# A change to a kernel

A Trainium2 kernel in Tile. Each change is traced through the code before it is run; then its result is given, and at the end why.

## The kernel

This version passes the check below.

~~~python
from contextlib import ExitStack, nullcontext
import concourse.bass as bass
import concourse.tile as tile
from concourse import mybir
from concourse._compat import with_exitstack
from concourse.masks import make_identity
F32 = mybir.dt.float32
I32 = mybir.dt.int32
AF = mybir.ActivationFunctionType
ALU = mybir.AluOpType
AX = mybir.AxisListType
PSUM = bass.MemoryType.PSUM
DRAM = bass.MemoryType.DRAM
P = 128
D = 512
DC = D // P
T = 512
TT = T // P
CTX = 8192
BLK = 512
NBLK = CTX // BLK
SPT = 4
NT = NBLK // SPT
NCHUNK = (CTX + T) // P
HD = 64
NPAIR = 4
NL = 8
DFF = 2048
NF = DFF // P
GS = 16
NG = T // GS
NES = 64
SCALE = HD**-0.5
C_GX, C_BX, C_GL, C_BL = 0, 4, 8, 12
C_BQ, C_BK, C_BV = 16, 48, 80
C_BF1 = 112
C_EB = C_BF1 + NL * NF
C_S1, C_B1, C_S2, C_B2 = (C_EB + NES // 2 + i * NL * DC for i in range(4))
NCOL = C_B2 + NL * DC
R_BO, R_S1, R_B1, R_BF2, R_S2, R_B2 = range(6)
K_MASK, K_GM, K_TIE, K_PICK = 0, 512, 520, 536
NSQ = NES * (P // GS) // P
NC = K_PICK
NK = NC + NSQ * P
@with_exitstack
def perceiver_kernel(
    ctx: ExitStack, tc: tile.TileContext, x, cx, wq_x, wkv_x, wo_x, wq, wk, wv, wo, wf1, wf2,
    ctrl, f1, f2, cols, rows, consts, trig, out,
):
    nc = tc.nc
    def pool(name, bufs, space=None, stack=ctx, **kw):
        if space is not None:
            kw["space"] = space
        return stack.enter_context(tc.tile_pool(name=name, bufs=bufs, **kw))
    cpool = pool("const", 1)
    res = pool("res", 1)
    small = pool("small", 4)
    BIGW = DC * 512
    def big_tile(p, name):
        return p.tile([P, BIGW], F32, tag="big", name=name)
    ident = cpool.tile([P, P], F32, name="ident")
    make_identity(nc, ident)
    x_sb = res.tile([P, TT, D], F32, name="x_sb")
    col = cpool.tile([P, NCOL], F32, name="col")
    def stt(eng, out, a, c, b, op0, op1):
        if eng is nc.vector:
            return eng.scalar_tensor_tensor(out, a, c, b, op0, op1)
        eng.tensor_scalar(out, a, c, None, op0)
        return eng.tensor_tensor(out, out, b, op1)
    latest = [None]
    def rsqrt_of(var, n, eps, eng=nc.vector):
        ve = small.tile([P, n], F32, tag=f"ve{n}", name="ve")
        eng.tensor_scalar(ve, var, eps, None, ALU.add)
        vh = small.tile([P, n], F32, tag=f"vh{n}", name="vh")
        eng.tensor_scalar(vh, ve, -0.5, None, ALU.mult)
        yg = small.tile([P, n], I32, tag=f"yg{n}", name="yg")
        eng.tensor_scalar(yg, ve.bitcast(I32), -0.5, float(0x5F3759DF), ALU.mult, ALU.add)
        y = yg.bitcast(F32)
        for _ in range(3):
            t = small.tile([P, n], F32, tag=f"nt{n}", name="nt")
            if n == 1:
                stt(eng, t, y, y, vh, ALU.mult, ALU.mult)
            else:
                eng.tensor_tensor(t, y, y, ALU.mult)
                eng.tensor_tensor(t, t, vh, ALU.mult)
            y2 = small.tile([P, n], F32, tag=f"ny{n}", name="ny")
            latest[0] = stt(eng, y2, t, 1.5, y, ALU.add, ALU.mult)
            y = y2
        return y
    def moments(src, n):
        mv = small.tile([P, n, 2], F32, tag=f"mv{n}", name="mv")
        for i in range(n):
            st = small.tile([P, 6], F32, tag="st", name="st")
            nc.vector.bn_stats(st, src[:, i, :])
            nc.vector.bn_aggr(mv[:, i, :], st)
        return mv
    def normalize(dst, src, n, eps, roots=None):
        mv, r = roots or (moments(src, n), None)
        if r is None:
            r = rsqrt_of(mv[:, :, 1], n, eps)
        for i in range(n):
            last = nc.vector.tensor_scalar(
                dst[:, i, :], src[:, i, :], mv[:, i, 0:1], r[:, i : i + 1], ALU.subtract, ALU.mult
            )
        return last
    def weights(p, src, name, queue=nc.sync):
        w = big_tile(p, name)[:, : DC * 512].rearrange("p (c f) -> p c f", c=DC)
        queue.dma_start(out=w, in_=src.rearrange("(c p) f -> p c f", p=P))
        return w
    xa = ExitStack()
    wpool = pool("x_w", 1, stack=xa)
    tmp = pool("x_tmp", 1, stack=xa)
    xnp = pool("x_feat", 4, stack=xa)
    cbp = pool("x_rows", 4, stack=xa)
    xpool = pool("xattn", 1, stack=xa)
    kvp = pool("x_kv", 27, stack=xa)
    sp = pool("x_s", 18, stack=xa)
    ps_s = pool("ps_s", 5, PSUM, stack=xa)
    ps_m = pool("ps_m", 1, PSUM, stack=xa)
    ps_o = pool("ps_o", 1, PSUM, stack=xa)
    xa.enter_context(tc.manual_schedule(engines={nc.tensor.engine}))
    def rows_tile(name):
        return cbp.tile([P, D], F32, tag="rows", name=name)
    def kv_tile(name):
        return kvp.tile([P, BLK], F32, tag="kv", name=name)
    def bank(name, shape=None):
        return ps_s.tile(shape or [P, BLK], F32, tag="s", name=name)
    loaded = [None]
    def load_rows(tiles, src, engines=(nc.sync,)):
        for t, dst in enumerate(tiles):
            loaded[0] = engines[t % len(engines)].dma_start(out=dst, in_=src[t * P : (t + 1) * P, :])
    mvs, roots = {}, {}
    behind, copied, newest = [None, None], [None], [None, None]
    def queued(behind_of):
        return tc.issue_after(behind_of[0].ins) if behind_of[0] else nullcontext()
    def moments_of(b, t):
        if t == 0:
            mvs[b] = small.tile([P, TT, 2], F32, tag="mvx", name="mvx")
        st = small.tile([P, 6], F32, tag="st", name="st")
        with queued(behind):
            nc.vector.bn_stats(st, rows_of[b][t])
            nc.vector.bn_aggr(mvs[b][:, t, :], st)
    def roots_of(b):
        eng = nc.gpsimd if b > 2 else nc.vector
        with queued(behind):
            r = rsqrt_of(mvs[b][:, :, 1], TT, 1e-5, eng)
        n = small.tile([P, TT], F32, tag="nmr", name="nmr")
        stt(eng, n, mvs[b][:, :, 0], -1.0, r, ALU.mult, ALU.mult)
        roots[b] = r, n
    def centre(b, t):
        src = rows_of[b][t]
        r, n = roots[b]
        if b == 1 and t % 2:
            nc.vector.tensor_scalar(src, src, r[:, t : t + 1], n[:, t : t + 1], ALU.mult, ALU.add)
            return
        with queued(copied):
            nc.scalar.activation(src, src, AF.Identity, bias=n[:, t : t + 1], scale=r[:, t : t + 1])
    def normalizing(b):
        yield from ((1 + t // 2, moments_of, b, t) for t in range(TT))
        yield (3, roots_of, b)
        yield from ((6 + t // 2, centre, b, t) for t in range(TT))
    wkv = wpool.tile([P, 2, DC, D], F32, tag="wkv", name="wkv")
    ones = cpool.tile([P, HD], F32, name="ones")
    nc.gpsimd.memset(ones, 1.0)
    qT = xpool.tile([P, NPAIR, T], F32, tag="qT", name="qT")
    oT = [xpool.tile([P, 2, T], F32, tag=f"oT{p}", name=f"oT{p}") for p in range(2)]
    oT += [x_sb[:, 2 * i : 2 * i + 2, :] for i in range(2)]
    H2 = HD // 2
    k_sb, v_sb, xT, part, rows_of, trigs = {}, {}, {}, {}, {}, {}
    def transpose_rows(b, dc, gcol, bcol):
        tiles = rows_of[b]
        pt = bank("pt")
        for t in range(TT):
            nc.tensor.transpose(pt[:, t * P : (t + 1) * P], tiles[t][:, dc * P : (dc + 1) * P], ident)
        xT[b, dc] = xnp.tile([P, BLK], F32, tag="xn", name="xn")
        scale, shift = (col[:, c + dc : c + dc + 1] for c in (gcol, bcol))
        if b == 1 and dc % 2:
            nc.vector.tensor_scalar(xT[b, dc], pt, scale, shift, ALU.mult, ALU.add)
        else:
            nc.scalar.activation(xT[b, dc], pt, AF.Identity, bias=shift, scale=scale)
    def keys_of(b, j):
        pk = bank("pk")
        for dc in range(DC):
            nc.tensor.matmul(
                pk, wkv[:, 0, dc, j * P : (j + 1) * P], xT[b, dc], start=(dc == 0), stop=(dc == DC - 1)
            )
        half = j % 2
        if half == 0:
            for c in ("cos0", "sin0", "sin1", "cos1"):
                part[c] = tmp.tile([P, BLK], F32, tag=c, name=c)
        if b == 0:
            nc.scalar.copy(part["cos" + str(half)], pk)
        else:
            for i, c in enumerate(("cos", "sin")):
                nc.vector.tensor_tensor(part[c + str(half)], pk, trigs[b][:, i, :], ALU.mult)
        if half == 0:
            return
        lo, hi = part["cos0"], part["cos1"]
        if b:
            nc.gpsimd.tensor_tensor(lo, lo, part["sin1"], ALU.subtract)
            nc.gpsimd.tensor_tensor(hi, hi, part["sin0"], ALU.add)
        for p in (j - 1, j):
            k_sb[b, p] = kv_tile(f"k{b}_{p}")
            for h in range(2):
                src = slice((p % 2 * 2 + h) * H2, (p % 2 * 2 + h + 1) * H2)
                for i, half_of in enumerate((lo, hi)):
                    o = h * HD + i * H2
                    nc.sync.dma_start(out=k_sb[b, p][o : o + H2, :], in_=half_of[src, :])
    def values_of(b, t):
        pv = bank("pv")
        for dc in range(DC):
            nc.tensor.matmul(
                pv, xT[b, dc][:, t * P : (t + 1) * P], wkv[:, 1, dc, :], start=(dc == 0), stop=(dc == DC - 1)
            )
        for p in range(NPAIR):
            if t == 0:
                v_sb[b, p] = kv_tile(f"v{b}_{p}")
            nc.scalar.copy(v_sb[b, p][:, t * P : (t + 1) * P], pv[:, p * P : (p + 1) * P])
    wo_last, x_last = [], []
    def fetch_block(b):
        rows_of[b] = [rows_tile(f"cb{t}") for t in range(TT)]
        load_rows(
            rows_of[b], cx[(b - 1) * BLK : b * BLK, :], (nc.sync, nc.scalar) if b == 1 else (nc.sync,)
        )
        if b == 1:
            with tc.issue_after(loaded[0].ins):
                nc.scalar.dma_start(out=col, in_=cols)
            fetch_weights(0)
        trigs[b] = xpool.tile([P, 2, BLK], F32, tag="trig", name="tg", bufs=1)
        nc.sync.dma_start(out=trigs[b], in_=trig[:, b - 1])
    def normalize_block(b):
        for _, f, *a in normalizing(b):
            f(*a)
    def fetch_last():
        wo_last.extend(rows_tile(f"wo{p}") for p in range(NPAIR))
        load_rows(wo_last, wo_x)
    def fetch_weights(i):
        nc.sync.dma_start(out=wkv[:, i], in_=wkv_x[:, i * D : (i + 1) * D].rearrange("(c p) f -> p c f", p=P))
    fetch_block(1)
    rows_of[0] = [kv_tile(f"lat{t}") for t in range(TT)]
    load_rows(rows_of[0], x)
    fetch_weights(1)
    wqx = [kv_tile(f"wqx{c}") for c in range(DC)]
    load_rows(wqx, wq_x)
    normalize_block(1)
    for dc in range(DC):
        transpose_rows(1, dc, C_GX, C_BX)
    for j in range(DC):
        keys_of(1, j)
        if j == 1:
            for t in range(2):
                values_of(1, t)
    fetch_block(2)
    normalize_block(0)
    normalize_block(0)
    for t in range(2, TT):
        values_of(1, t)
    for dc in range(DC):
        transpose_rows(0, dc, C_GL, C_BL)
    for p in range(NPAIR):
        pk = bank("pq")
        for dc in range(DC):
            nc.tensor.matmul(
                pk, wqx[dc][:, p * P : (p + 1) * P], xT[0, dc], start=(dc == 0), stop=(dc == DC - 1)
            )
        nc.vector.tensor_scalar(qT[:, p, :], pk, SCALE, None, ALU.mult)
    for j in range(DC):
        keys_of(0, j)
        values_of(0, j)
    normalize_block(2)
    STEP = 3.25
    units, met, k = [], [0] * NPAIR, 0
    while min(met) < NCHUNK:
        p = k % NPAIR
        upto = min(NCHUNK, int(3 + STEP * k)) if k else 4
        if upto > met[p]:
            units.append((p, met[p], upto))
            met[p] = upto
        k += 1
    size = [c1 - c0 for p, c0, c1 in units]
    last_of = {p: max(u for u in range(len(units)) if units[u][0] == p) for p in range(NPAIR)}
    steps = [(u, i) for u, n in enumerate(size) for i in range(n)]
    end = [(sum(size[: u + 1]) - 1) // 2 for u in range(len(units))]
    todo = {}
    def at(s, f, *a):
        todo.setdefault(s, []).append((f, a))
    for b in range(2, NBLK + 1):
        begin, gap = 8 * (b - 2), 1 if b < NBLK else 2
        for dc in range(DC):
            if dc == 2 and b > 2:
                at(begin, values_of, b - 1, TT - 1)
            at(begin, transpose_rows, b, dc, C_GX, C_BX)
        at(begin, *((fetch_block, b + 1) if b < NBLK else (fetch_last,)))
        pieces = *((keys_of, j) for j in range(2)), (values_of, 0), *((keys_of, j) for j in (2, 3)), (values_of, 1), (values_of, 2)
        for j, (f, i) in enumerate(pieces, 1):
            at(begin + j * gap, f, b, i)
        for e, f, *a in normalizing(b + 1) if b < NBLK else ():
            at(begin + e, f, *a)
    at(begin + 8 * gap, values_of, NBLK, TT - 1)
    pieced = set(todo)
    scores, mx, mrow, alpha, mbc, es, po = {}, {}, {}, {}, {}, {}, {}
    def score(u, i):
        p, c0, c1 = units[u]
        b, o = divmod((c0 + i) * P, BLK)
        pc = [ps_s.tile([P, T], F32, tag="s", name="pc") for h in range(2)]
        for h in range(2):
            hs = slice(h * HD, (h + 1) * HD)
            nc.tensor.matmul(pc[h], k_sb[b, p][hs, o : o + P], qT[hs, p, :], start=True, stop=True)
        sc = scores[u, i] = sp.tile([P, 2, T], F32, tag="s", name="sc")
        for h in range(2):
            copied[0] = nc.scalar.copy(sc[:, h, :], pc[h])
            if i == 1:
                if h == 0:
                    mx[u] = xpool.tile([P, 2, T], F32, tag="mx", name="mx")
                behind[0] = nc.vector.tensor_tensor(mx[u][:, h, :], pc[h], scores[u, 0][:, h, :], ALU.max)
            elif i:
                behind[0] = nc.vector.tensor_tensor(mx[u][:, h, :], pc[h], mx[u][:, h, :], ALU.max)
    def maxima(u):
        p = units[u][0]
        new = small.tile([P, 2 * TT], F32, tag="mrow", name="mrow", bufs=8)
        for h in range(2):
            pt = bank("pmx", [P, TT, P])
            for qc in range(TT):
                nc.tensor.transpose(pt[:, qc, :], mx[u][:, h, qc * P : (qc + 1) * P], ident)
            hs = slice(h * TT, (h + 1) * TT)
            if p in mrow:
                nc.vector.tensor_reduce(pt[:, 0, :TT], pt, AX.X, ALU.max)
                newest[1] = nc.vector.tensor_tensor(new[:, hs], pt[:, 0, :TT], mrow[p][:, hs], ALU.max)
            else:
                nc.vector.tensor_reduce(new[:, hs], pt, AX.X, ALU.max)
        if p in mrow:
            a = alpha[u] = small.tile([P, 2 * TT], F32, tag="alpha", name="alpha", bufs=4)
            nc.gpsimd.tensor_tensor(a, mrow[p], new, ALU.subtract)
            nc.scalar.activation(a, a, AF.Exp)
        mrow[p] = new
    def maxima_rows(u):
        mbc[u] = ps_m.tile([P, 2, T], F32, tag="m", name="mbc")
        m = mrow[units[u][0]]
        for c in range(2 * TT):
            h, qc = divmod(c, TT)
            nc.tensor.transpose(
                mbc[u][:, h, qc * P : (qc + 1) * P], m[:, c : c + 1].to_broadcast([P, P]), ident
            )
    def shrink(u):
        p = units[u][0]
        pa = bank("pa")
        for qc in range(TT):
            for h in range(2):
                c = h * TT + qc
                nc.tensor.matmul(
                    pa[h * HD : (h + 1) * HD, qc * P : (qc + 1) * P],
                    alpha[u][:, c : c + 1].to_broadcast([P, HD]), ident,
                    start=True, stop=True,
                )
        nc.vector.tensor_tensor(
            oT[p], oT[p], pa.unsqueeze(1).to_broadcast([P, 2, T]), ALU.mult
        )
    def exponentials(u, i, late=False):
        sc = scores[u, i]
        with tc.issue_after((newest if late else behind)[1].ins):
            nc.vector.tensor_tensor(sc, sc, mbc[u], ALU.subtract)
        nc.scalar.activation(sc, sc, AF.Exp)
        if u in direct:
            return
        if i == 1:
            es[u] = (
                xpool.tile([P, 2, T], F32, tag="es", name="es") if u % 2 or units[u][2] < NCHUNK else
                xpool.tile([P, 2, BLK], F32, tag="trig", name="es", bufs=1)
            )
            nc.gpsimd.tensor_tensor(es[u], scores[u, 0], sc, ALU.add)
        elif i:
            nc.gpsimd.tensor_tensor(es[u], es[u], sc, ALU.add)
    def weigh(u, i):
        p, c0, c1 = units[u]
        b, t = divmod(c0 + i, TT)
        if i == 0:
            po[u] = bank("po") if u == len(size) - 2 else ps_o.tile([P, T], F32, tag="o", name="po")
            if u in direct:
                pds[u] = bank("pd")
        for h in range(2):
            nc.tensor.matmul(
                po[u][h * HD : (h + 1) * HD, :],
                v_sb[b, p][:, t * P + h * HD : t * P + (h + 1) * HD],
                scores[u, i][:, h, :], start=(i == 0), stop=(i == c1 - c0 - 1),
            )
        for h in range(2) if u in direct else ():
            nc.tensor.matmul(
                pds[u][h * HD : (h + 1) * HD, :], ones, scores[u, i][:, h, :],
                start=(i == 0), stop=(i == c1 - c0 - 1),
            )
        if i == c1 - c0 - 1:
            gather(oT[p][:, 0, :], po[u], u)
    outT, pds, recip, pcs = {}, {}, {}, []
    direct = {len(size) - 1}
    finals = sorted(range(NPAIR), key=lambda p: last_of[p])
    def project(ps, tiles):
        for t in tiles:
            if ps[0] == finals[0]:
                pcs.append(bank("pc") if t == TT - 1 else ps_s.tile([P, D], F32, tag="s", name="pc"))
            for p in ps:
                nc.tensor.matmul(
                    pcs[t], outT[p][:, t * P : (t + 1) * P], wo_last[p],
                    start=(p == finals[0]), stop=(p == finals[-1]),
                )
    def gather(dst, src, u):
        if u in alpha:
            nc.vector.tensor_tensor(dst, src, dst, ALU.add)
        else:
            nc.scalar.copy(dst, src)
    def sums(u):
        p = units[u][0]
        pd = pds[u] if u in direct else bank("pd")
        for h in range(2) if u not in direct else ():
            nc.tensor.matmul(pd[h * HD : (h + 1) * HD, :], ones, es[u][:, h, :], start=True, stop=True)
        gather(oT[p][:, 1, :], pd, u)
    def sums_by_query(u):
        p = units[u][0]
        pt = bank("psr", [P, TT, P])
        for qc in range(TT):
            nc.tensor.transpose(pt[:, qc, :], oT[p][:, 1, qc * P : (qc + 1) * P], ident)
        recip[p] = small.tile([P, TT, 2], F32, tag="recip", name="recip", bufs=2)
        nc.vector.reciprocal(recip[p], pt[:, :, 0:P:HD])
    def ones_over(u):
        p = units[u][0]
        pb = bank("pb")
        for qc in range(TT):
            for h in range(2):
                nc.tensor.matmul(
                    pb[h * HD : (h + 1) * HD, qc * P : (qc + 1) * P],
                    recip[p][:, qc, h : h + 1].to_broadcast([P, HD]), ident,
                    start=True, stop=True,
                )
        outT[p] = kv_tile(f"out{p}")
        nc.vector.tensor_tensor(outT[p], oT[p][:, 0, :], pb, ALU.mult)
    late_maxima, late_exponentials, late_weigh = (
        (lambda u: maxima(u)), (lambda u, i: exponentials(u, i, True)), (lambda u, i: weigh(u, i))
    )
    last = -1
    for u, n in enumerate(size):
        at(end[u], maxima if end[u] in pieced else late_maxima, u)
        at(end[u] + 1, maxima_rows, u)
        if units[u][1]:
            at(end[u] + 2, shrink, u)
        span = size[u + 1] if u + 1 < len(size) else n
        first = last + 1 if u + 2 < len(size) else 0
        for i in range(n):
            d = end[u] + 1 + i * span // n // 2
            at(d, late_exponentials if d in end[-3:] else exponentials, u, i)
            last = max(d + 1, first)
            at(last, late_weigh if u == len(size) - 2 and last == end[-1] else weigh, u, i)
        at(last, sums, u)
        if u == last_of[units[u][0]] and u + 1 < len(size):
            at(last + 1, sums_by_query, u)
            at(last + 2, ones_over, u)
    rank = {maxima_rows: 0, maxima: 2, exponentials: 3, shrink: 4, ones_over: 4, weigh: 5, sums: 6, late_weigh: 6.5, late_maxima: 7, late_exponentials: 8}
    for d in range(max(todo) + 1):
        behind[1] = behind[0]
        for s in steps[2 * d : 2 * d + 2]:
            score(*s)
        for f, a in sorted(todo.get(d, []), key=lambda e: rank.get(e[0], 1)):
            f(*a)
    x_last.extend(kv_tile(f"xl{t}") for t in range(TT))
    load_rows(x_last, x)
    sums_by_query(len(size) - 1)
    project(finals[:3], (0,))
    ones_over(len(size) - 1)
    rooted = {}
    for t in range(TT):
        project(finals[3:] if t == 0 else finals, (t,))
        with tc.issue_after(latest[0].ins) if t else nullcontext():
            nc.vector.tensor_tensor(x_sb[:, t, :], pcs[t], x_last[t], ALU.add)
        if t == 0:
            mv = moments(x_sb[:, :1], 1)
            rooted[0] = mv, rsqrt_of(mv[:, :, 1], 1, 1e-5)
    xa.close()
    big = pool("big", 2 * NT, reuse_waits="tile")
    def layer_weights(l):
        w = [weights(big, m[l], f"{n}{l}") for m, n in ((wk, "wk"), (wq, "wq"), (wv, "wv"), (wo, "wo"))]
        w.append([weights(big, wf1[l][:, i * 512 : (i + 1) * 512], f"w1_{l}_{i}") for i in range(4)])
        w.append([weights(big, wf2[l][i * 512 : (i + 1) * 512, :], f"w2_{l}_{i}") for i in range(4)])
        return w
    first = layer_weights(0)
    fc_ = pool("f_c", 1)
    w_c = fc_.tile([P, DC, NES], F32, name="w_c")
    nc.sync.dma_start(out=w_c, in_=ctrl.rearrange("(c p) e -> p c e", p=P))
    cst = fc_.tile([P, NC], F32, name="cst")
    nc.sync.dma_start(out=cst, in_=consts[:, :NC])
    pick = fc_.tile([NES, NSQ, P], F32, name="pick")
    nc.sync.dma_start(
        out=pick, in_=consts[:NES, K_PICK : K_PICK + NSQ * P].rearrange("s (q r) -> s q r", q=NSQ)
    )
    perm = fc_.tile([NES, T], F32, name="perm")
    def transpose_into(dst, src, t, space, tag):
        pt = space.tile([P, DC, P], F32, tag=tag, name="pt")
        for dc in range(DC):
            nc.tensor.transpose(pt[:, dc, :], src[:, dc * P : (dc + 1) * P], ident)
        nc.scalar.copy(dst[:, :, t * P : (t + 1) * P], pt)
    with ExitStack() as s_:
        mm = pool("ps_mm", 5, PSUM, stack=s_)
        acc = pool("ps_acc", 3, PSUM, stack=s_)
        cpl = pool("s_cur", 2, stack=s_)
        rpool = pool("s_rows", 1, stack=s_)
        gpool = pool("s_g", 4, stack=s_)
        hpool = pool("s_h", NF, stack=s_)
        e_ = ExitStack()
        qkv = pool("s_qkv", 2, stack=e_, side="right")
        fea = pool("s_fea", 4, stack=e_, side="right")
        H = T // 2
        EARLY = 5
        ncol = rpool.tile([P, C_BV - C_BQ], F32, name="ncol")
        nc.vector.tensor_scalar(ncol, col[:, C_BQ:C_BV], -1.0, None, ALU.mult)
        def elu1(ps, c, e, accum=None):
            n = ps.shape[-1]
            m = qkv.tile([P, n], F32, tag=f"m{n}", name="m")
            nc.scalar.activation(m, ps, AF.Relu, bias=ncol[:, c - C_BQ : c - C_BQ + 1], scale=-1.0)
            r = qkv.tile([P, n], F32, tag=f"r{n}", name="r")
            nc.scalar.activation(r, ps, AF.Relu, bias=col[:, c : c + 1])
            nc.scalar.activation(m, m, AF.Exp, scale=-1.0)
            nc.vector.scalar_tensor_tensor(m, m, -1.0, r, ALU.add, ALU.add)
            if accum is None:
                nc.vector.tensor_scalar(e, m, 1.0, None, ALU.add)
            else:
                nc.vector.tensor_scalar(e, m, 1.0, None, ALU.add, ALU.add, accum_out=accum)
        def feature(ps, w, c0, xT, t0=0, n=T):
            for dc in range(DC):
                nc.tensor.matmul(
                    ps[:, t0 : t0 + n], w[:, dc, c0 : c0 + P], xT[:, dc, t0 : t0 + n],
                    start=(dc == 0), stop=(dc == DC - 1),
                )
        def features(chunks, xT, turns, done):
            held = [(mm.tile([P, T], F32, tag="mm", name="ps"), *c) for c in chunks[:EARLY]]
            def tile_of(t, chunks_):
                for i in chunks_:
                    ps, w, c0 = held[i]
                    feature(ps, w, c0, xT, t * P, P)
                    if t % 2:
                        done(i, ps, (t - 1) * P, H)
            def half(t0, chunks_):
                for i in chunks_:
                    ps, w, c0 = held[i]
                    feature(ps, w, c0, xT, t0, H)
                    done(i, ps, t0, H)
            if 1 in turns:
                tile_of(0, (0, 1))
                turns[1]()
                tile_of(0, (2,))
                tile_of(1, (0, 1, 2))
            else:
                half(0, (0, 1, 2))
            half(0, (3,))
            turns[2]()
            half(0, (4,))
            turns[3]()
            tile_of(2, (0, 1))
            tile_of(3, (0, 1))
            half(H, (2, 3, 4))
            for i, (w, c0) in enumerate(chunks[EARLY:], EARLY):
                ps = mm.tile([P, T], F32, tag="mm", name="ps")
                feature(ps, w, c0, xT)
                done(i, ps, 0, T)
        def finish(ps, old, bias, t, eng):
            g = gpool.tile([P, D], F32, tag="g", name="g")
            nc.vector.tensor_tensor(g, ps, bias, ALU.add)
            nc.scalar.activation(g, g, AF.Gelu_apprx_tanh)
            nc.vector.tensor_tensor(g, g, old[:, t, :], ALU.add)
            mv = small.tile([P, 1, 2], F32, tag="mv1", name="mv")
            st = small.tile([P, 6], F32, tag="st", name="st")
            nc.vector.bn_stats(st, g)
            nc.vector.bn_aggr(mv[:, 0, :], st)
            r = rsqrt_of(mv[:, :, 1], 1, 1e-6)
            if eng is None:
                return g, mv[:, 0, 0:1], r
            if eng is nc.vector:
                last = nc.vector.tensor_scalar(g, g, mv[:, 0, 0:1], r, ALU.subtract, ALU.mult)
            else:
                n = small.tile([P, 1], F32, tag="nmr1", name="nmr")
                last = nc.vector.scalar_tensor_tensor(n, mv[:, 0, 0:1], -1.0, r, ALU.mult, ALU.mult)
                nc.scalar.activation(g, g, AF.Identity, bias=n, scale=r)
            return g, last
        def affine(dst, g, scale, shift):
            nc.vector.tensor_tensor(dst, g, scale, ALU.mult)
            nc.vector.tensor_tensor(dst, dst, shift, ALU.add)
        def turn(dst, g, t, c_scale, c_shift):
            pt = acc.tile([P, DC, P], F32, tag="acc", name="pt")
            for dc in range(DC):
                nc.tensor.transpose(pt[:, dc, :], g[:, dc * P : (dc + 1) * P], ident)
            for dc in range(DC):
                nc.scalar.activation(
                    dst[:, dc, t * P : (t + 1) * P], pt[:, dc, :], AF.Identity,
                    bias=col[:, c_shift + dc : c_shift + dc + 1], scale=col[:, c_scale + dc : c_scale + dc + 1],
                )
        def returned(t, chunks, pf=None):
            pf = acc.tile([P, D], F32, tag="acc", name="pf") if pf is None else pf
            for fc in chunks:
                nc.tensor.matmul(
                    pf, hT[fc][:, t * P : (t + 1) * P], w_2[fc // 4][:, fc % 4, :],
                    start=(fc == 0), stop=(fc == NF - 1),
                )
            return pf
        cur = cpl.tile([P, TT, D], F32, tag="cur", name="cur0")
        curT = cpl.tile([P, DC, T], F32, tag="curT", name="curT0")
        last = None
        for t in range(TT):
            with tc.issue_after(last.ins) if t else nullcontext():
                last = normalize(cur[:, t : t + 1], x_sb[:, t : t + 1], 1, 1e-5, rooted.get(t))
        s_.enter_context(tc.manual_schedule(engines={nc.tensor.engine}))
        transpose_into(curT, cur[:, 0, :], 0, acc, "acc")
        turns = {t: lambda dst=curT, src=cur[:, t, :], t=t: transpose_into(dst, src, t, acc, "acc") for t in (1, 2, 3)}
        for l in range(NL):
            w_k, w_q, w_v, w_o, w_1, w_2 = layer_weights(l) if l else first
            row = []
            for i in range(6):
                rt = rpool.tile([P, D], F32, tag="row", name=f"row{l}_{i}", bufs=9)
                nc.scalar.dma_start(out=rt, in_=rows[l, i].partition_broadcast(P))
                row.append(rt)
            kf, ksum, qf, y, vt = {}, {}, {}, {}, {}
            def taken(i, ps, t0, n):
                ac = i % DC
                ts = slice(t0, t0 + n)
                ps = ps[:, ts]
                if i < DC:
                    if t0 == 0:
                        kf[ac] = fea.tile([P, T], F32, tag="k", name="kf")
                        ksum[ac] = small.tile([P, 3], F32, tag="ksum", name="ksum", bufs=6)
                    k = ksum[ac]
                    elu1(ps, C_BK + l * DC + ac, kf[ac][:, ts], k[:, t0 // H : t0 // H + 1])
                    if t0:
                        nc.vector.tensor_tensor(k[:, 2:3], k[:, 0:1], k[:, 1:2], ALU.add)
                elif i < 2 * DC:
                    if t0 == 0:
                        qf[ac] = fea.tile([P, T], F32, tag="q", name="qf", bufs=2)
                    elu1(ps, C_BQ + l * DC + ac, qf[ac][:, ts])
                    if t0 + n == T:
                        y[ac] = fea.tile([P, T], F32, tag="y", name="y")
                        nc.vector.tensor_scalar(y[ac], qf[ac], ksum[ac][:, 2:3], 1e-6, ALU.mult, ALU.add)
                        nc.vector.reciprocal(y[ac], y[ac])
                        nc.gpsimd.tensor_tensor(y[ac], qf[ac], y[ac], ALU.mult)
                else:
                    c = C_BV + l * DC + ac
                    kvs = small.tile([P, 1], F32, tag="kvs", name="kvs")
                    nc.vector.scalar_tensor_tensor(
                        kf[ac], ps, col[:, c : c + 1], kf[ac], ALU.add, ALU.mult, accum_out=kvs
                    )
                    nc.vector.tensor_scalar(y[ac], y[ac], kvs, None, ALU.mult)
                    vt[ac] = y[ac]
            chunks = [(w, ac * P) for w in (w_k, w_q, w_v) for ac in range(DC)]
            features(chunks, curT, turns, taken)
            mid = cpl.tile([P, TT, D], F32, tag="cur", name="mid")
            midT = cpl.tile([P, DC, T], F32, tag="curT", name="midT")
            c1, c2 = (C_S1 + l * DC, C_B1 + l * DC), (C_S2 + l * DC, C_B2 + l * DC)
            gs = {}
            for t in range(TT):
                po = acc.tile([P, D], F32, tag="acc", name=f"po_{l}_{t}")
                for ac in range(DC):
                    if t == TT - 1 and ac == 2:
                        turn(midT, gs[0], 0, *c1)
                    nc.tensor.matmul(
                        po, vt[ac][:, t * P : (t + 1) * P], w_o[:, ac, :], start=(ac == 0), stop=(ac == DC - 1)
                    )
                gs[t], last = finish(po, cur, row[R_BO], t, nc.scalar)
            turns = {t: lambda dst=midT, g=gs[t], t=t, c=c1: turn(dst, g, t, *c) for t in (1, 2, 3)}
            hT = {}
            def hidden(fc, ps, t0, n):
                if t0 == 0:
                    hT[fc] = hpool.tile([P, T], F32, tag="h", name="h")
                ts = slice(t0, t0 + n)
                c = C_BF1 + l * NF + fc
                nc.scalar.activation(
                    hT[fc][:, ts], ps[:, ts], AF.Gelu_apprx_tanh, bias=col[:, c : c + 1]
                )
            features([(w_1[fc // 4], (fc % 4) * P) for fc in range(NF)], midT, turns, hidden)
            with tc.issue_after(last.ins):
                for t in range(TT):
                    affine(mid[:, t, :], gs[t], row[R_S1], row[R_B1])
            cur = cpl.tile([P, TT, D], F32, tag="cur", name="cur")
            if l + 1 == NL:
                break
            curT = cpl.tile([P, DC, T], F32, tag="curT", name="curT")
            for t in range(TT):
                pf = returned(t, range(NF))
                gs[t], last = finish(pf, mid, row[R_BF2], t, nc.vector)
                affine(cur[:, t, :], gs[t], row[R_S2], row[R_B2])
                if t and t < 3:
                    turn(curT, gs[t - 1], t - 1, *c2)
            turns = {t: lambda dst=curT, g=gs[t], t=t, c=c2: turn(dst, g, t, *c) for t in (2, 3)}
        e_.close()
        fs = pool("f_sel", 1, stack=s_, side="right")
        ft = pool("f_t", 2, stack=s_, side="right")
        w_f1 = [weights(big, f1[:, i * 512 : (i + 1) * 512], f"f1_{i}") for i in range(8)]
        z, zT = cur, cpl.tile([P, DC, T], F32, tag="curT", name="zT")
        selT = [fs.tile([P, NES, NG], F32, name=f"selT{dc}") for dc in range(DC)]
        GT = P // GS
        bds = {}
        def token_of(shape, name):
            return rpool.tile(shape, F32, tag="row", name=name, bufs=9)
        for t in range(TT):
            nc.gpsimd.tensor_tensor(x_sb[:, t, :], x_sb[:, t, :], row[R_B2], ALU.add)
        def renewed(t):
            g, mean, r = finish(pfs[t], mid, row[R_BF2], t, None)
            nc.vector.scalar_tensor_tensor(g, g, mean, row[R_S2], ALU.subtract, ALU.mult)
            nc.vector.scalar_tensor_tensor(x_sb[:, t, :], g, r, x_sb[:, t, :], ALU.mult, ALU.add)
            normalize(z[:, t : t + 1], x_sb[:, t : t + 1], 1, 1e-5)
        def turned(t):
            transpose_into(zT, z[:, t, :], t, mm, "mm")
        def chosen(t):
            ts = slice(t * P, (t + 1) * P)
            pl = mm.tile([NES, P], F32, tag="mm", name="pl")
            for dc in range(DC):
                nc.tensor.matmul(pl, w_c[:, dc, :], zT[:, dc, ts], start=(dc == 0), stop=(dc == DC - 1))
            lg = ft.tile([NES, GT, GS], F32, tag="lg", name="lg")
            nc.vector.tensor_tensor(
                lg, pl.rearrange("p (g s) -> p g s", s=GS),
                cst[:NES, K_TIE : K_TIE + GS].unsqueeze(1).to_broadcast([NES, GT, GS]), ALU.add,
            )
            gm = ft.tile([NES, GT], F32, name="gm")
            nc.vector.tensor_reduce(gm, lg, AX.X, ALU.max)
            nc.vector.tensor_tensor(
                perm[:, ts].rearrange("p (g s) -> p g s", s=GS), lg,
                gm.unsqueeze(2).to_broadcast([NES, GT, GS]), ALU.is_equal,
            )
        def spread(t):
            pp = mm.tile([P, NES], F32, tag="mm", name="pp")
            nc.tensor.transpose(pp, perm[:, t * P : (t + 1) * P], ident[:NES, :NES])
            bds[t] = token_of([P, NES, GT], "bd")
            nc.vector.tensor_tensor(
                bds[t], pp.unsqueeze(2).to_broadcast([P, NES, GT]),
                cst[:, K_GM : K_GM + GT].unsqueeze(1).to_broadcast([P, NES, GT]), ALU.mult,
            )
        def selected(t, dc):
            psl = mm.tile([P, NES, GT], F32, tag="mm", name="psl")
            nc.tensor.matmul(
                psl.rearrange("p e g -> p (e g)"), z[:, t, dc * P : (dc + 1) * P],
                bds[t].rearrange("p e g -> p (e g)"), start=True, stop=True,
            )
            eng = nc.vector.tensor_copy if (t, dc) in by_dve else nc.scalar.copy
            eng(selT[dc].rearrange("p e (g t) -> p e g t", t=TT)[:, :, :, t], psl)
        by_dve = (0, 0), (3, 0), (3, 2)
        px = []
        def taking(q):
            pe = mm.tile([P, T], F32, tag="mm", name="pe")
            nc.tensor.matmul(pe, pick[:, q, :], perm, start=True, stop=True)
            px.append(token_of([P, T], f"px{q}"))
            nc.vector.tensor_tensor(px[q], pe, cst[:, K_MASK : K_MASK + T], ALU.mult)
        pfs = {}
        between = {
            (2, 0): ((turned, 0),), (2, 1): ((chosen, 0),), (2, 2): ((spread, 0),),
            (3, 0): ((turned, 1),), (3, 1): ((chosen, 1),), (3, 2): ((spread, 1),),
        }
        for t in range(TT):
            for i in range(4):
                pfs[t] = returned(t, range(4 * i, 4 * i + 4), pfs.get(t))
                for f, *a in between.get((t, i), ()):
                    f(*a)
            renewed(t)
        w_f2 = []
        for o in range(4):
            w_f2.append([hpool.tile([P, D], F32, tag="h", name=f"f2_{o}_{k}") for k in range(4)])
            for k in range(4):
                nc.sync.dma_start(out=w_f2[o][k], in_=f2[o * 512 + k * P : o * 512 + (k + 1) * P, :])
        for o in (4, 5):
            w = cpl.tile([P, DC, D], F32, tag=("curT", "cur")[o % 2], name=f"f2_{o}")
            nc.sync.dma_start(out=w, in_=f2[o * 512 : (o + 1) * 512, :].rearrange("(c p) f -> p c f", p=P))
            w_f2.append([w[:, k, :] for k in range(4)])
        turned(2)
        selected(0, 0)
        chosen(2)
        for dc in range(1, DC):
            selected(0, dc)
        spread(2)
        for dc in range(DC):
            selected(1, dc)
        for dc in range(2):
            selected(2, dc)
        turned(3)
        selected(2, 2)
        chosen(3)
        selected(2, 3)
        spread(3)
        taking(0)
        for dc in range(DC):
            selected(3, dc)
        for q in range(1, NSQ):
            taking(q)
        inn = [token_of([P, 4 * (P // NG), NG], f"inn{i}") for i in range(2)]
        it2 = [
            cpl.tile([P, TT, D], F32, tag=("curT", "cur")[q % 2], name=f"it2_{q}") for q in range(NSQ)
        ]
        po = [
            (acc if t < 3 else mm).tile([P, D], F32, tag="acc" if t < 3 else "mm", name=f"po_f{t}")
            for t in range(TT)
        ]
        pics = {}
        def inner(o):
            pi = mm.tile([P, 2, HD], F32, tag="mm", name="pi")
            for e in range(2):
                for dc in range(DC):
                    for k in range(4):
                        c = 2 * k + e
                        nc.tensor.matmul(
                            pi[k * NG : (k + 1) * NG, e, :], selT[dc][:, 8 * o + c, :],
                            w_f1[o][:, dc, c * HD : (c + 1) * HD], start=(dc == 0), stop=(dc == DC - 1),
                        )
            pics[o] = ft.tile([P, 2, HD], F32, tag="lg", name="pic")
            nc.scalar.copy(pics[o], pi)
        def features_first(o):
            pt = mm.tile([P, 4, NG], F32, tag="mm", name="pti")
            nc.tensor.transpose(
                pt.rearrange("p k g -> p (k g)"), pics[o].rearrange("p e f -> p (e f)"), ident
            )
            i = inn[o // 4][:, 4 * (o % 4) : 4 * (o % 4) + 4, :]
            bcol = col[:, C_EB + 4 * o : C_EB + 4 * o + 4]
            nc.vector.tensor_tensor(i, pt, bcol.unsqueeze(2).to_broadcast([P, 4, NG]), ALU.add)
            nc.vector.tensor_scalar(i, i, 0.0, None, ALU.max)
        def outer(o):
            pis = [mm.tile([P, D], F32, tag="mm", name=f"pis{e}") for e in range(2)]
            for k in range(4):
                for e in range(2):
                    hs = slice(e * HD, (e + 1) * HD)
                    nc.tensor.matmul(
                        pis[e][k * NG : (k + 1) * NG, :], inn[o // 4][hs, 4 * (o % 4) + k, :], w_f2[o][k][hs, :],
                        start=True, stop=True,
                    )
            for e in range(2):
                it = token_of([P, D], "it") if e else gpool.tile([P, D], F32, tag="g", name="it")
                (nc.scalar.copy if e else nc.vector.tensor_copy)(it, pis[e])
                j = 2 * (o % 2) + e
                for t in range(TT):
                    (nc.sync if e else nc.gpsimd).dma_start(
                        out=it2[o // 2][j * NG : (j + 1) * NG, t, :],
                        in_=it.rearrange("(r t) d -> t r d", t=TT)[t],
                    )
        def returning(q):
            for t in range(TT):
                nc.tensor.matmul(
                    po[t], px[q][:, t * P : (t + 1) * P], it2[q][:, t, :], start=(q == 0), stop=(q == NSQ - 1)
                )
        NO = NES // 8
        for o in range(NO + 2):
            if o < NO:
                inner(o)
            if o < 2:
                w = weights(big, f2[(6 + o) * 512 : (7 + o) * 512, :], f"f2_{6 + o}", nc.scalar)
                w_f2.append([w[:, k, :] for k in range(4)])
            if 0 <= o - 1 < NO:
                features_first(o - 1)
            if o == 7:
                returning(0)
            if o >= 2:
                outer(o - 2)
        for q in range(1, NSQ):
            returning(q)
        for t in range(TT):
            y = gpool.tile([P, D], F32, tag="g", name="y")
            nc.vector.tensor_tensor(y, po[t], x_sb[:, t, :], ALU.add)
            (nc.scalar if t % 2 else nc.sync).dma_start(out=out[t * P : (t + 1) * P, :], in_=y)
def _constants():
    import numpy as np
    f = np.float32
    c = np.zeros((P, NK), f)
    rows = np.arange(P)
    c[:, K_MASK : K_MASK + T] = np.arange(T)[None, :] // GS % (P // GS) == rows[:, None] % (P // GS)
    c[:, K_GM : K_GM + P // GS] = np.arange(P // GS)[None, :] == rows[:, None] // GS
    c[:, K_TIE : K_TIE + GS] = np.linspace(0.0, 1e-6, GS).astype(f)
    j, k = rows // NG, rows % NG // (P // GS)
    for q in range(NSQ):
        c[8 * (2 * q + j // 2) + j % 2 + 2 * k, K_PICK + q * P + rows] = 1.0
    inv = (f(1.0) / np.power(f(10000.0), np.arange(0, HD, 2, dtype=f) / f(HD))).astype(f)
    theta = np.arange(CTX, dtype=f)[None, :] * inv[rows % (HD // 2)][:, None]
    trig = np.stack([np.cos(theta), np.sin(theta)], 1).astype(f)
    trig = trig.reshape(P, 2, NBLK, BLK).transpose(0, 2, 1, 3)
    return c, np.ascontiguousarray(trig)
def kernel(**inputs):
    import numpy as np
    import concourse.bacc as bacc
    from concourse.bass_utils import run_bass_kernel_spmd
    a = {k: np.asarray(v) for k, v in inputs.items()}
    xa, at, ff = ({k[len(s):]: v for k, v in a.items() if k.startswith(s)} for s in ("L0_xattn_", "L0_attn_", "L0_ffn_"))
    def by_feature(v):
        return v.reshape(-1, P).T
    cols = np.concatenate(
        [by_feature(v) for v in (
            xa["gamma_x"], xa["beta_x"], xa["gamma_l"], xa["beta_l"],
            at["bq"], at["bk"], at["bv"], at["bf1"], ff["bias"],
            at["ln1_s"], at["ln1_b"], at["ln2_s"], at["ln2_b"],
        )], axis=1,
    )
    rows = np.stack([at[k] for k in ("bo", "ln1_s", "ln1_b", "bf2", "ln2_s", "ln2_b")], axis=1)
    consts, trig = _constants()
    halves = np.arange(D).reshape(2, 4, 2, HD // 2).transpose(0, 2, 1, 3).reshape(D)
    halves = np.concatenate([halves, D + np.arange(D)])
    send = {
        "x": a["x"].reshape(T, D), "cx": a["ctx_1024"].reshape(CTX, D),
        "wq_x": xa["Wq"], "wkv_x": xa["Wkv"][:, halves], "wo_x": xa["Wo"],
        "wq": at["Wq"], "wk": at["Wk"], "wv": at["Wv"], "wo": at["Wo"], "wf1": at["Wf1"], "wf2": at["Wf2"],
        "ctrl": ff["controller"].reshape(D, NES), "f1": ff["f1"].reshape(D, NES * HD),
        "f2": ff["f2"].reshape(NES * HD, D),
        "cols": cols, "rows": rows, "consts": consts, "trig": trig,
    }
    nc = bacc.Bacc("TRN2", target_bir_lowering=False, num_devices=1)
    arrays, args = {}, []
    for name, v in send.items():
        v = np.ascontiguousarray(v)
        arrays[f"in_{name}"] = v
        args.append(
            nc.dram_tensor(f"in_{name}", v.shape, mybir.dt.from_np(v.dtype), kind="ExternalInput").ap()
        )
    out = nc.dram_tensor("out_0", (T, D), F32, kind="ExternalOutput")
    args.append(out.ap())
    with tile.TileContext(nc) as tc:
        perceiver_kernel(tc, *args)
    r = run_bass_kernel_spmd(nc, [arrays], core_ids=[0])
    return r.results[0]["out_0"].reshape(1, T, D)
~~~

## The check

Each version is built for the chip and then run in the instruction-level simulator with its race detector on. The run must end, and the outputs must be finite and agree with the reference within bounds. A version can fail by a data race, a semaphore race, a deadlock, NaN or inf, wrong values, a read of memory that it has not written, or a refusal by the build. The simulator fills memory that was never written with NaN and refuses most reads of bytes that still belong to an earlier tile. Tile gives a tile its slot at its first write; tiles of one tag take their slots in the order in which the code first writes them, while other ready work may be reordered; a deadlock over slots is found when the kernel is built.

## Change 1, to the kernel above

~~~diff
--- before.py
+++ after.py
@@ -558,6 +558,83 @@
                 ps = mm.tile([P, T], F32, tag="mm", name="ps")
                 feature(ps, w, c0, xT)
                 done(i, ps, 0, T)
+        class Seven:
+            def __init__(self, chunks, xT, sums_w, sums_x, tiles, out):
+                self.chunks, self.xT, self.tiles, self.out = chunks, xT, tiles, out
+                self.sw = sums_w.rearrange("p t d -> p (t d)").rearrange(
+                    "p (b s k m) -> p b s k m", b=2, s=4, k=2
+                )
+                self.sx = sums_x.rearrange("p c t -> p (c t)").rearrange("p (s k t) -> p s k t", s=4, k=2)
+                self.held, self.ps, self.o = {}, {}, {}
+            def a(self, p, i, j):
+                w, c0 = self.chunks[2 * p + i]
+                return w[:, 2 * j : 2 * j + 2, c0 : c0 + P]
+            def b(self, i, j, t0=0, n=H):
+                return self.xT[:, 2 * i : 2 * i + 2, j * H + t0 : j * H + t0 + n]
+            def weight_sums(self, p, which):
+                if 2 * p >= len(self.chunks):
+                    return
+                s1, s2, s3, s4 = (self.sw[:, p % 2, i] for i in range(4))
+                of = {
+                    1: (s1, self.a(p, 1, 0), self.a(p, 1, 1), ALU.add),
+                    2: (s2, s1, self.a(p, 0, 0), ALU.subtract),
+                    3: (s3, self.a(p, 0, 0), self.a(p, 1, 0), ALU.subtract),
+                    4: (s4, self.a(p, 0, 1), s2, ALU.subtract),
+                }
+                for i in which:
+                    nc.gpsimd.tensor_tensor(*of[i])
+            def token_sums(self, t):
+                t1, t2, t3, t4 = (self.sx[:, i, :, t * P : (t + 1) * P] for i in range(4))
+                b11, b12, b21, b22 = (self.b(i, j, t * P, P) for i in range(2) for j in range(2))
+                nc.vector.tensor_tensor(t1, b12, b11, ALU.subtract)
+                nc.vector.tensor_tensor(t2, b22, t1, ALU.subtract)
+                nc.gpsimd.tensor_tensor(t3, b22, b12, ALU.subtract)
+                return nc.vector.tensor_tensor(t4, b21, t2, ALU.subtract)
+            def product(self, ps, lhs, rhs):
+                for k in range(2):
+                    nc.tensor.matmul(ps, lhs[:, k], rhs[:, k], start=(k == 0), stop=(k == 1))
+            def bank(self, *halves):
+                b = acc.tile([P, 2, H], F32, tag="acc", name="pw")
+                for j, h in enumerate(halves):
+                    self.ps[h] = b[:, j, :]
+            def p12(self, p, t0=0, n=H):
+                if t0 == 0:
+                    self.held[p] = mm.tile([P, 2, H], F32, tag="mm", name="ps")
+                p1, p2 = (self.held[p][:, j, :] for j in range(2))
+                for j, ps in enumerate((p1, p2)):
+                    self.product(ps[:, t0 : t0 + n], self.a(p, 0, j), self.b(j, 0, t0, n))
+                if t0 + n == H:
+                    o0, o1 = self.o[p] = self.tiles(p)
+                    nc.scalar.copy(o1[:, :H], p1)
+                    nc.vector.tensor_tensor(o0[:, :H], o1[:, :H], p2, ALU.add)
+                    self.out(2 * p, o0[:, :H])
+            def p6(self, p, t0=0, n=H):
+                self.product(self.ps[p, 6][:, t0 : t0 + n], self.sw[:, p % 2, 1], self.sx[:, 1, :, t0 : t0 + n])
+                if t0 + n == H:
+                    o0, o1 = self.o[p]
+                    nc.vector.tensor_tensor(o0[:, H:], o1[:, :H], self.ps[p, 6], ALU.add)
+            def p7(self, p):
+                self.product(self.ps[p, 7], self.sw[:, p % 2, 2], self.sx[:, 2])
+                o0, o1 = self.o[p]
+                nc.vector.tensor_tensor(o1[:, :H], o0[:, H:], self.ps[p, 7], ALU.add)
+            def p5(self, p, t0=0, n=H):
+                self.product(self.ps[p, 5][:, t0 : t0 + n], self.sw[:, p % 2, 0], self.sx[:, 0, :, t0 : t0 + n])
+            def add5(self, p):
+                o0, o1 = self.o[p]
+                nc.vector.tensor_tensor(o1[:, H:], o1[:, :H], self.ps[p, 5], ALU.add)
+                nc.vector.tensor_tensor(o0[:, H:], o0[:, H:], self.ps[p, 5], ALU.add)
+            def p3(self, p):
+                self.product(self.ps[p, 3], self.sw[:, p % 2, 3], self.b(1, 1))
+                o = self.o[p][0][:, H:]
+                nc.vector.tensor_tensor(o, o, self.ps[p, 3], ALU.add)
+                self.out(2 * p, o)
+            def p4(self, p):
+                ps = self.held[p][:, 1, :]
+                self.product(ps, self.a(p, 1, 1), self.sx[:, 3])
+                o = self.o[p][1]
+                last = nc.vector.tensor_tensor(o[:, :H], o[:, :H], ps, ALU.add)
+                self.out(2 * p + 1, o)
+                return last
         def finish(ps, old, bias, t, eng):
             g = gpool.tile([P, D], F32, tag="g", name="g")
             nc.vector.tensor_tensor(g, ps, bias, ALU.add)
@@ -660,18 +737,66 @@
                 gs[t], last = finish(po, cur, row[R_BO], t, nc.scalar)
             turns = {t: lambda dst=midT, g=gs[t], t=t, c=c1: turn(dst, g, t, *c) for t in (1, 2, 3)}
             hT = {}
-            def hidden(fc, ps, t0, n):
-                if t0 == 0:
+            def hidden(fc, h):
+                c = C_BF1 + l * NF + fc
+                nc.scalar.activation(h, h, AF.Gelu_apprx_tanh, bias=col[:, c : c + 1])
+            def hidden_tiles(p):
+                for fc in (2 * p, 2 * p + 1):
                     hT[fc] = hpool.tile([P, T], F32, tag="h", name="h")
-                ts = slice(t0, t0 + n)
-                c = C_BF1 + l * NF + fc
-                nc.scalar.activation(
-                    hT[fc][:, ts], ps[:, ts], AF.Gelu_apprx_tanh, bias=col[:, c : c + 1]
-                )
-            features([(w_1[fc // 4], (fc % 4) * P) for fc in range(NF)], midT, turns, hidden)
+                return hT[2 * p], hT[2 * p + 1]
+            s7 = Seven(
+                [(w_1[fc // 4], (fc % 4) * P) for fc in range(NF)], midT, cur, curT, hidden_tiles, hidden
+            )
             with tc.issue_after(last.ins):
-                for t in range(TT):
-                    affine(mid[:, t, :], gs[t], row[R_S1], row[R_B1])
+                for i in range(1, 5):
+                    for p in range(2):
+                        s7.weight_sums(p, (i,))
+            for p in range(2):
+                s7.p12(p, 0, P)
+            turns[1]()
+            s7.p12(2, 0, P)
+            for p in range(3):
+                s7.p12(p, P, P)
+            s7.p12(3)
+            turns[2]()
+            s7.token_sums(0)
+            s7.p12(4)
+            turns[3]()
+            s7.token_sums(1)
+            for i in (5, 6):
+                s7.bank((0, i), (1, i))
+                for p in range(2):
+                    (s7.p5 if i == 5 else s7.p6)(p, 0, P)
+            for f in (s7.p5, s7.p6):
+                for p in range(2):
+                    f(p, P, P)
+            s7.bank((0, 7), (1, 7))
+            for p in range(2):
+                s7.p7(p)
+                s7.add5(p)
+                s7.weight_sums(p + 2, (1, 2, 3))
+            for p in range(2):
+                s7.p4(p)
+            s7.bank((0, 3), (1, 3))
+            for p in range(2):
+                s7.p3(p)
+                s7.weight_sums(p + 2, (4,))
+            for p in range(2, NF // 2):
+                if p > 2:
+                    s7.p12(p + 2) if p + 2 < NF // 2 else None
+                s7.bank((p, 6), (p, 7))
+                s7.p6(p)
+                s7.p7(p)
+                s7.bank((p, 5), (p, 3))
+                s7.p5(p)
+                s7.add5(p)
+                s7.weight_sums(p + 2, (1, 2, 3))
+                s7.p3(p)
+                s7.weight_sums(p + 2, (4,))
+                last = s7.p4(p)
+                if p - 2 < TT:
+                    with tc.issue_after(last.ins):
+                        affine(mid[:, p - 2, :], gs[p - 2], row[R_S1], row[R_B1])
             cur = cpl.tile([P, TT, D], F32, tag="cur", name="cur")
             if l + 1 == NL:
                 break
~~~

### Trace

1. The diff, hunk by hunk.
 - Hunk 1 adds class `Seven`, a seven-product 2x2 block scheme. It views two passed tiles as scratch (`sw`, `sx`) and uses PSUM tags `mm` (`held`) and `acc` (`bank`), with sums on GpSimd and DVE and products on TensorE.
 - Hunk 2 rewrites `hidden`, adds `hidden_tiles` (tag `h`, 16 slots), builds `s7` on `midT` with `cur` and `curT` as scratch, and replaces `features(...)` by an explicit schedule. `affine` into `mid` moves into the pair loop.

2. Shapes. `cur` is [128, 4, 512], or 2048 columns. "p (b s k m)" with b=2, s=4, k=2 leaves m=128. `curT` is also 2048 columns; s=4, k=2 leaves t=256=H. `a(p,i,j)` is `w[:, 2j:2j+2, c0:c0+128]`, [128,2,128], the same shape as a slot of `sw`. `b(i,j,t0,n)` is [128,2,n]. The operands of each `tensor_tensor` agree, and `lhs[:, k]`, `rhs[:, k]` are [128,128] and [128,n≤256]. H, P, `mm`, `acc` and `nc` are closure names bound before the first call.

3. Is the algebra right? Let A_ij be `a(p,i,j)` and B_ij be `b(i,j)` (contraction half, token half).
 - s1=A21+A22, s2=s1-A11, s3=A11-A21, s4=A12-s2.
 - The generator yields b11, b12, b21, b22 in that order. t1=B12-B11, t2=B22-t1, t3=B22-B12, t4=B21-t2, the negative of the usual T4.
 - `p12` gives P1 into `o1[:, :H]` and P1+P2=C11 into `o0[:, :H]`.
 - `p6`: `o0[:, H:]`=P1+s2·t2=U2. `p7`: `o1[:, :H]`=U2+s3·t3=U3.
 - `add5`: `o1[:, H:]`=U3+P5=C22, then `o0[:, H:]`=U2+P5. `p3` adds s4·B22 to give C12. `p4` adds A22·t4 to U3, and the flipped sign makes that C21.
 All four blocks are right. The chunk index 2p goes with o0 and 2p+1 with o1, which matches `c = C_BF1 + l * NF + fc`.

4. Is an intermediate overwritten or put through Gelu too early? `p12` calls `out` on `o0[:, :H]` only, a finished block. P1 in `o1[:, :H]` is read by `p6` before `p7` replaces it. `p7` reads U2 before `add5` alters it. `p3` activates only `o0[:, H:]`, and `p4` activates all of o1 after `add5`. For p=0 and 1 the order is p5, p6, p7, add5, p4, p3; for p≥2 it is p6, p7, p5, add5, p3, p4. Both satisfy this.

5. Are `cur` and `curT` dead when used as scratch? The last reader of `cur` is `nc.vector.tensor_tensor(g, g, old[:, t, :], ALU.add)` for t=3, traced before `weight_sums`. The last readers of `curT` are the q/k/v products, traced before `token_sums`. Tile orders the GpSimd and DVE writes behind those reads. The fence `tc.issue_after(last.ins)` names a vector instruction while the sums run on GpSimd, so it adds no edge there; correctness rests on the tracked write-after-read, which exists. The next `cur` and `curT` tiles take slots after the scratch accesses, which belong to the old tiles.

6. Reuse of `sw[:, p % 2]`. First trip: after `p7(0)` and `add5(0)`, `weight_sums(2, (1,2,3))` overwrites s1..s3 of slot 0. Their readers p5(0), p6(0), p7(0), s2(0) made from s1, and s4(0) made from s2, are all earlier. Middle trip p=4: sums for 6 follow p6, p7, p5 of 4, and s4 follows p3(4). Trips p=6,7 ask for 8 and 9; `2 * p >= len(self.chunks)` is 16≥16, so they return. Pairs 2 and 3 are prepared by the opening loop before their products.

7. Are the token columns there in time? `p12(0,0,128)` reads midT tokens 0..127, written by `turn(midT, gs[0], 0, *c1)`. `turns[1]` precedes the `P, P` calls and `p12(3)`. `turns[2]` gives 256..383 before `token_sums(0)`, which needs 0..127 and 256..383. `turns[3]` gives 384..511 before `token_sums(1)`. `p5(p,0,P)` reads the first half of each `sx` slot, and `p7` the whole of slot 2, after both calls. No read comes before its write.

8. PSUM bits. Two products share a bank, and `first_mm` clears the whole bank's bits, as the Trainium skill states in its PSUM page. Does an open group lose its sum? `product` issues its k=0 and k=1 matmuls back to back, and each output is a closed group before another starts in that bank. Even p5(0,0..127), p5(1,0..127), p5(0,128..255), p5(1,128..255) are four closed pairs on disjoint columns. Clearing leaves data, so earlier results survive. `p4` writes into `held[p][:, 1, :]`, whose P2 was read in `p12`.

9. Bank conflicts. PE writes `ps[1,6]` while DVE may read `ps[0,6]`, both in one bank; likewise p7 beside p6's add, and p3 beside `add5`. Each pair lies in one tile, where Tile serialises two engines on a bank. In `p12`, ACT reads p1, and the DVE read of p2 also needs o1 from that copy, so those reads are ordered too.

10. PSUM slots. `mm` has 5: held 0..4 fill them. `p12(5)` comes at p=3 (p=2 skips by `if p > 2`), after `p4(0)`, `p4(1)` and `p4(2)` free three. `acc` has 3: (5), (6), (7) fill them; bank (0,3) can take that of 6, whose adds are done earlier in the code. Each later trip needs two, with predecessors finished by earlier products. TensorE runs in traced order and every needed release rests on earlier instructions, so no cycle forms. Each tile is 2×256×4=2048 bytes, one bank.

11. Tag `h`: 8 pairs are 16 tiles in 16 slots; the previous layer's are freed by `returned`, earlier on TensorE. The `big` tiles gain GpSimd readers, but w_1[0..3] and the four before them need 8 slots at most, and w_2 waits on q/k/v/o weights, used earlier. No cycle there.

12. `affine` runs for p=2..5, giving t=0..3: all of `mid` is written before `finish(pf, mid, ...)`. Each waits on an earlier `p4` of the same engine. `gs` stays live till then; gpool's next `g` comes later.

13. Legality. GpSimd touches only SBUF: `w_1`, `cur`, `midT`, `curT`. Each DVE add has one PSUM input. All operands start at partition 0. No SBUF tile is added.

14. Precision. One level of this scheme in fp32 enlarges rounding by a small factor. The later `is_equal` selection could flip on a near tie, over 32 groups by 64 experts; differences of about 1e-6 make that unlikely.

15. Weighing. No certain fault was found. The riskiest access is the GpSimd overwrite of `cur`, closed by the tracked read in `finish`; next is the reuse of `sw`, closed by the order `p7`, `add5`, `weight_sums(p + 2, (1, 2, 3))`. What remains is rounding in the selection. The forecast is a pass.

Verdict before the run: it passes the check (chance of passing: 88 in 100).

### Result

The version passed the check. It also gave the right result on a Trainium2 chip.

## Why change 1 passed

A near version deadlocked:

~~~text
DeadlockException: Deadlock detected!
Tile wk1_9221 (needed by I-9222, InstDMACopy from kernel.py::108) is waiting for a slot of tag 'big' of pool 'big' (bufs=8); all of that tag's slots are held by w1_0_0_8170, w1_0_1_8172, w1_0_2_8174, w1_0_3_8176, w2_0_0_8178, w2_0_1_8180, w2_0_2_8182, w2_0_3_8184.
Tile ps_8855 (needed by I-8856, InstMatmult from kernel.py::594) is waiting for a slot of tag 'mm' of pool 'ps_mm' (bufs=5); all of that tag's slots are held by ps_8722, ps_8727, ps_8741, ps_8773, ps_8796.
[cut]
~~~

From that version to this one (the hunks that bear on the fault; 3 others are left out):

~~~diff
--- before.py
+++ after.py
@@ -572,60 +572,68 @@
             def b(self, i, j, t0=0, n=H):
                 return self.xT[:, 2 * i : 2 * i + 2, j * H + t0 : j * H + t0 + n]
-            def weight_sums(self, p):
+            def weight_sums(self, p, which):
                 if 2 * p >= len(self.chunks):
                     return
                 s1, s2, s3, s4 = (self.sw[:, p % 2, i] for i in range(4))
-                for o, x, y, op in (
-                    (s1, self.a(p, 1, 0), self.a(p, 1, 1), ALU.add),
-                    (s2, s1, self.a(p, 0, 0), ALU.subtract),
-                    (s4, self.a(p, 0, 1), s2, ALU.subtract),
-                    (s3, self.a(p, 0, 0), self.a(p, 1, 0), ALU.subtract),
-                ):
-                    nc.gpsimd.tensor_tensor(o, x, y, op)
+                of = {
+                    1: (s1, self.a(p, 1, 0), self.a(p, 1, 1), ALU.add),
+                    2: (s2, s1, self.a(p, 0, 0), ALU.subtract),
+                    3: (s3, self.a(p, 0, 0), self.a(p, 1, 0), ALU.subtract),
+                    4: (s4, self.a(p, 0, 1), s2, ALU.subtract),
+                }
+                for i in which:
+                    nc.gpsimd.tensor_tensor(*of[i])
             def token_sums(self, t):
                 t1, t2, t3, t4 = (self.sx[:, i, :, t * P : (t + 1) * P] for i in range(4))
-                (b11, b12), (b21, b22) = ((self.b(i, j, t * P, P) for j in range(2)) for i in range(2))
+                b11, b12, b21, b22 = (self.b(i, j, t * P, P) for i in range(2) for j in range(2))
                 nc.vector.tensor_tensor(t1, b12, b11, ALU.subtract)
                 nc.vector.tensor_tensor(t2, b22, t1, ALU.subtract)
                 nc.gpsimd.tensor_tensor(t3, b22, b12, ALU.subtract)
                 return nc.vector.tensor_tensor(t4, b21, t2, ALU.subtract)
-            def product(self, ps, lhs, rhs, more):
+            def product(self, ps, lhs, rhs):
                 for k in range(2):
-                    nc.tensor.matmul(ps, lhs[:, k], rhs[:, k], start=(k == 0 and not more), stop=(k == 1))
-            def summed(self, p, half, i, t0, n, more):
-                self.product(
-                    self.ps[p][:, half, t0 : t0 + n], self.sw[:, p % 2, i], self.sx[:, i, :, t0 : t0 + n], more
-                )
+                    nc.tensor.matmul(ps, lhs[:, k], rhs[:, k], start=(k == 0), stop=(k == 1))
+            def bank(self, *halves):
+                b = acc.tile([P, 2, H], F32, tag="acc", name="pw")
+                for j, h in enumerate(halves):
+                    self.ps[h] = b[:, j, :]
             def p12(self, p, t0=0, n=H):
                 if t0 == 0:
-                    self.ps[p] = mm.tile([P, 2, H], F32, tag="mm", name="ps")
-                for j in range(2):
-                    self.product(self.ps[p][:, j, t0 : t0 + n], self.a(p, 0, j), self.b(j, 0, t0, n), False)
+                    self.held[p] = mm.tile([P, 2, H], F32, tag="mm", name="ps")
+                p1, p2 = (self.held[p][:, j, :] for j in range(2))
+                for j, ps in enumerate((p1, p2)):
+                    self.product(ps[:, t0 : t0 + n], self.a(p, 0, j), self.b(j, 0, t0, n))
                 if t0 + n == H:
                     o0, o1 = self.o[p] = self.tiles(p)
-                    nc.scalar.copy(o1[:, :H], self.ps[p][:, 0, :])
-                    nc.vector.tensor_tensor(o0[:, :H], o1[:, :H], self.ps[p][:, 1, :], ALU.add)
-                    self.out(2 * p, o0[:, :H], o0[:, :H])
+                    nc.scalar.copy(o1[:, :H], p1)
+                    nc.vector.tensor_tensor(o0[:, :H], o1[:, :H], p2, ALU.add)
+                    self.out(2 * p, o0[:, :H])
+            def p6(self, p, t0=0, n=H):
+                self.product(self.ps[p, 6][:, t0 : t0 + n], self.sw[:, p % 2, 1], self.sx[:, 1, :, t0 : t0 + n])
+                if t0 + n == H:
+                    o0, o1 = self.o[p]
+                    nc.vector.tensor_tensor(o0[:, H:], o1[:, :H], self.ps[p, 6], ALU.add)
+            def p7(self, p):
+                self.product(self.ps[p, 7], self.sw[:, p % 2, 2], self.sx[:, 2])
+                o0, o1 = self.o[p]
+                nc.vector.tensor_tensor(o1[:, :H], o0[:, H:], self.ps[p, 7], ALU.add)
             def p5(self, p, t0=0, n=H):
-                self.summed(p, 1, 0, t0, n, False)
-                if t0 + n == H:
-                    nc.scalar.copy(self.o[p][1][:, H:], self.ps[p][:, 1, :])
-            def p6(self, p, t0=0, n=H):
-                self.summed(p, 0, 1, t0, n, True)
-                if t0 + n == H:
-                    nc.scalar.copy(self.o[p][0][:, H:], self.ps[p][:, 0, :])
+                self.product(self.ps[p, 5][:, t0 : t0 + n], self.sw[:, p % 2, 0], self.sx[:, 0, :, t0 : t0 + n])
+            def add5(self, p):
+                o0, o1 = self.o[p]
+                nc.vector.tensor_tensor(o1[:, H:], o1[:, :H], self.ps[p, 5], ALU.add)
+                nc.vector.tensor_tensor(o0[:, H:], o0[:, H:], self.ps[p, 5], ALU.add)
             def p3(self, p):
-                self.product(self.ps[p][:, 1, :], self.sw[:, p % 2, 3], self.b(1, 1), True)
+                self.product(self.ps[p, 3], self.sw[:, p % 2, 3], self.b(1, 1))
                 o = self.o[p][0][:, H:]
-                nc.vector.tensor_tensor(o, o, self.ps[p][:, 1, :], ALU.add)
-                self.out(2 * p, o, o)
-            def p7(self, p):
-                self.summed(p, 0, 2, 0, H, True)
-                o = self.o[p][1][:, H:]
-                nc.vector.tensor_tensor(o, o, self.ps[p][:, 0, :], ALU.add)
-                self.out(2 * p + 1, o, o)
+                nc.vector.tensor_tensor(o, o, self.ps[p, 3], ALU.add)
+                self.out(2 * p, o)
             def p4(self, p):
-                self.product(self.ps[p][:, 0, :], self.a(p, 1, 1), self.sx[:, 3], True)
-                self.out(2 * p + 1, self.o[p][1][:, :H], self.ps[p][:, 0, :])
+                ps = self.held[p][:, 1, :]
+                self.product(ps, self.a(p, 1, 1), self.sx[:, 3])
+                o = self.o[p][1]
+                last = nc.vector.tensor_tensor(o[:, :H], o[:, :H], ps, ALU.add)
+                self.out(2 * p + 1, o)
+                return last
         def finish(ps, old, bias, t, eng):
             g = gpool.tile([P, D], F32, tag="g", name="g")
@@ -753,29 +763,39 @@
             s7.p12(4)
             turns[3]()
-            last = s7.token_sums(1)
-            for t0 in (0, P):
-                for f in (s7.p5, s7.p6):
-                    for p in range(2):
-                        f(p, t0, P)
-            for f in (s7.p3, s7.p7):
+            s7.token_sums(1)
+            for i in (5, 6):
+                s7.bank((0, i), (1, i))
                 for p in range(2):
-                    f(p)
-                    if f is s7.p7:
-                        s7.weight_sums(p + 2)
-            s7.p12(5)
-            s7.p4(0)
+                    (s7.p5 if i == 5 else s7.p6)(p, 0, P)
+            for f in (s7.p5, s7.p6):
+                for p in range(2):
+                    f(p, P, P)
+            s7.bank((0, 7), (1, 7))
+            for p in range(2):
+                s7.p7(p)
+                s7.add5(p)
+                s7.weight_sums(p + 2, (1, 2, 3))
+            for p in range(2):
+                s7.p4(p)
+            s7.bank((0, 3), (1, 3))
+            for p in range(2):
+                s7.p3(p)
+                s7.weight_sums(p + 2, (4,))
             for p in range(2, NF // 2):
+                if p > 2:
+                    s7.p12(p + 2) if p + 2 < NF // 2 else None
+                s7.bank((p, 6), (p, 7))
+                s7.p6(p)
+                s7.p7(p)
+                s7.bank((p, 5), (p, 3))
                 s7.p5(p)
-                s7.p6(p)
-                s7.p4(p - 1)
+                s7.add5(p)
+                s7.weight_sums(p + 2, (1, 2, 3))
                 s7.p3(p)
-                s7.p7(p)
-                s7.weight_sums(p + 2)
-                if p in (3, 5):
-                    s7.p12({3: 6, 5: 7}[p])
-            s7.p4(NF // 2 - 1)
-            with tc.issue_after(last.ins):
-                for t in range(TT):
-                    affine(mid[:, t, :], gs[t], row[R_S1], row[R_B1])
+                s7.weight_sums(p + 2, (4,))
+                last = s7.p4(p)
+                if p - 2 < TT:
+                    with tc.issue_after(last.ins):
+                        affine(mid[:, p - 2, :], gs[p - 2], row[R_S1], row[R_B1])
             cur = cpl.tile([P, TT, D], F32, tag="cur", name="cur")
             if l + 1 == NL:
~~~

Most fragile was the turnover of the five `mm` slots. TensorE is under `manual_schedule`, so it keeps the written order, and a slot must be freed by something that does not wait for the matmul that wants it or for TensorE work behind it.

In the near version each pair kept all its products in one tile, `self.ps[p]`, last used in `p4(p)`. `p12(0)` to `p12(4)` filled the five slots, then `s7.p12(5)` stood directly before `s7.p4(0)`. The first release lay behind the waiting matmul. The message fits: `ps_8855`, needed by matmul `I-8856`, waits on five `ps` tiles, likely pairs 0 to 4. `wk1_9221` waiting on the eight `w1_0`/`w2_0` tiles is likely a consequence, since those need the stalled products. No program was built, so nothing reached a chip.

Here `for p in range(2): s7.p4(p)` runs before the pair loop, and `if p > 2:` puts `p12(5)` at p=3, after `p4(0)`, `p4(1)` and `p4(2)`. The other products sit in `acc` banks; before a request needs a fourth slot, the readers of an earlier bank are already traced, as `p6`'s adds are before `s7.bank((0, 3), (1, 3))`. The rule comes from the message and the code's written TensorE order.

The trace in hindsight. One detail of step 7 is false: `p5(p, 0, P)` reads the first half of `sx` slot 0 only, and it is `p6` that reads slot 1; the order argued there still holds. The other steps stand. Step 10 decided the case: `p12(5)` comes after three `p4` calls, and the three `acc` banks turn over behind earlier adds; the first point rules out the very cycle the near version met. Steps 3 and 4 recount correctly: the negated t4 makes P4 an addition, and no block passes through Gelu before it is complete. Step 5 is right that the `issue_after` naming a vector instruction adds no edge to GpSimd sums. Step 14's size of rounding was an estimate; the passing run and the right result on the chip settle that doubt for these inputs. Step 11's `big` count also holds: eight slots, twelve weight tiles a layer.

To carry over. When a rewrite holds several PSUM tiles of one tag across a manually ordered TensorE stream, list each tile's last use and check that it is written before the first matmul that needs the slot again, or at least does not wait for that matmul or for TensorE work behind it.
